# A change to a kernel

A Trainium2 kernel in raw Bass. Each change is traced through the code before it is run; then its result is given, and at the end why.

## The inputs

The reference program's inputs, by name, type and shape:

~~~text
L0_attn_x: float32 [1, 2048, 128]
L0_attn_W1: float32 [128, 512]
L0_attn_b1: float32 [512]
L0_attn_W2: float32 [128, 128]
L0_attn_b2: float32 [128]
L0_attn_gamma: float32 [128]
L0_attn_beta: float32 [128]
L0_ffn_w_gate: float32 [352, 128]
L0_ffn_w_up: float32 [352, 128]
L0_ffn_w_down: float32 [128, 352]
~~~

## The kernel

This version passes the check below. Parts that the changes do not touch are left out, as marked.

~~~python
from contextlib import ExitStack
import concourse.bass as bass
from concourse import mybir
F32 = mybir.dt.float32
BF16 = mybir.dt.bfloat16
U32 = mybir.dt.uint32
ALU = mybir.AluOpType
ACT = mybir.ActivationFunctionType
AX_X = mybir.AxisListType.X
P = 128
EPS = 1e-5
BLOCK = 16
FP4_MAX = 6.0
SCALE_MIN = 1e-12
JUST_BELOW = 1.0 - 2.0 ** -22
EXPONENT = 0x7F800000
Q_TERMS = (0, 0, 1, 1, 0, 2)
K_TERMS = (0, 1, 0, 1, 2, 0)
WIDTHS = (256,) * 6 + (128,) * 4
class Count:
    def __init__(self):
        self.n = 0
    def next(self):
        self.n += 1
        return self.n
def build(nc, x, W1, b1, W2, b2, gamma, beta, w_gate, w_up, w_down, out):
    _, S, D = x.shape
    FF = w_gate.shape[0]
    HD = 8
    CH = 512
    NCH = S // CH
    KT = S // P
    TPC = CH // P
    SLOTS = 8
    M = 4
    FEAT = 3
    PARTS = 5
    TERMS = len(Q_TERMS)
    RING = 3
    SB = 3
    LAG = 2
    WARM_UP = 5
    KEEP_WARM = {"y": 5, "xqT": 27, "gate": 2, "hqT": 22, "down": 2}
    FT = [(0, P), (P, P), (2 * P, FF - 2 * P)]
    NBF = FF // BLOCK
    NBD = D // BLOCK
# ... lines 47 to 50 left out
    STEPS = [(c, g, i) for c, w in enumerate(WIDTHS) for g in range(M * w // CH) for i in range(KT)]
    BEGIN = [STEPS.index((c, 0, 0)) for c in range(len(WIDTHS))] + [len(STEPS)]
    M_ORDER = (0, 2, 1, 3)
    def ms(c, g):
        per = CH // WIDTHS[c]
        return M_ORDER[g * per:(g + 1) * per]
    AV = [6 + c % 2 for c in range(len(WIDTHS))]
    def spare_bank(at):
        return 13 - AV[STEPS[at - LAG][0]] if at >= LAG else 7
    PREP_AT = {0: ("k", 1280), 1: ("v", 1), 3: ("k", 1792), 5: ("v", 2), 8: ("v", 3), 10: ("u", 0),
               12: ("q", 256), 14: ("u", 1), 16: ("q", 512), 18: ("u", 2), 20: ("u", 3), 22: ("q", 1024),
               24: ("q", 1536), 27: ("w2", 0), 29: ("gate", 0), 31: ("up", 0), 33: ("down", 0)}
    TAIL = KT - 1
    WIDE, DENSE = KT - 6, KT - 2
    EVEN = {"y": 3, "xqT": 7, "gate": 9, "up": 11, "hqT": 15, "down": 17}
    ODD = {"y": 18, "xqT": 22, "gate": 24, "up": 26, "hqT": 30, "down": 31}
    TILE_AT = {t: (BEGIN[t // 2 + 1], ODD if t % 2 else EVEN) for t in range(WIDE)}
# ... lines 68 to 71 left out
    JOB_AT = {at: (kind, i, None) for at, (kind, i) in PREP_AT.items()}
    for t, (base, offsets) in TILE_AT.items():
        JOB_AT |= {base + d: (kind, 0, t) for kind, d in offsets.items()}
    JOBS = [JOB_AT[at] for at in sorted(JOB_AT)]
    JOB_BANK = [spare_bank(at) for at in sorted(JOB_AT)]
    job_no = {job: k for k, job in enumerate(JOBS)}
    ACT_JOBS = [k for k, (kind, i, tile) in enumerate(JOBS)
                if kind in ("k", "q", "v", "u") or (kind == "gate" and tile is not None)]
    VEC_JOBS = [k for k in range(len(JOBS)) if k not in ACT_JOBS]
    def chunk_of(tile):
        return max(c for c in range(len(WIDTHS)) if Q0[c] <= tile * P)
    UNITS = [("k", 0, 256), ("q", 0, 256), ("k", 256, 512), ("k", 768, 512), ("k", 1280, 512), ("k", 1792, 256),
             ("q", 256, 256), ("q", 512, 512), ("q", 1024, 512), ("q", 1536, 512)]
    unit_no = {unit[:2]: n for n, unit in enumerate(UNITS)}
    with ExitStack() as ctx:
        def sb(name, shape, dt=F32):
            return ctx.enter_context(nc.sbuf_tensor(name, shape, dt))
        def sem(name):
            return ctx.enter_context(nc.semaphore(name))
        ps = ctx.enter_context(nc.psum_tensor("ps", [P, 8, CH], F32))
        ident = sb("ident", [P, P])
        mean_mat = sb("mean_mat", [P, P])
        ones_row = sb("ones_row", [1, P])
        minus_half = sb("minus_half", [P, 1])
        eps_col = sb("eps_col", [P, 1])
        zeros = sb("zeros", [P, CH], BF16)
        table_probe = sb("table_probe", [P, 1])
        x_sb = sb("x_sb", [P, KT, D])
        w1_sb = sb("w1_sb", [D, 4 * D])
        w1_qk = sb("w1_qk", [D, 2, D])
        b1_col = sb("b1_col", [P, 3])
        BV = 3 * 32
# ... lines 104 to 124 left out
        uT = sb("uT", [P, S])
        v_sb = sb("v_sb", [P, 2, TPC * D])
        v_pad = sb("v_pad", [P, KT, M, D])
        k_stack = sb("k_stack", [P, SLOTS, S], BF16)
        q_stack = sb("q_stack", [P, SLOTS, S], BF16)
# ... lines 130 to 132 left out
            def __init__(self, buffers):
                (self.stats, self.mv, self.ve, self.rstd, self.amax, self.scale, self.rscale, self.x1p,
                 self.x1, self.xn, self.magic, self.gate, self.hqT, self.x2) = buffers
        shapes = {"stats": [P, 6], "mv": [P, 3, 2], "ve": [P, 1], "rstd": [P, 3], "amax": [P, NBF],
                  "scale": [P, NBF], "rscale": [P, NBF], "x1p": [P, D], "x1": [P, D],
                  "xn": [P, FF], "magic": [P, FF], "gate": [P, FF], "hqT": [P, 3, P], "x2": [P, D]}
        ROWS = [Rows([sb(f"{name}_{k}", shape) for name, shape in shapes.items()]) for k in "ab"]
        TAIL_ROWS = [ROWS[tile % 2] for tile in range(TAIL, KT)]
        xqT = sb("xqT", [D, 2, P])
        TAIL_SMALL, TAIL_GATE, TAIL_UP = (6, 7), (0, 4), (1, 5)
        x_loaded = [sem(f"x_loaded{n}") for n in range(5)]
        zeros_ready, ident_ready, consts_ready = sem("zeros_ready"), sem("ident_ready"), sem("consts_ready")
        b1_rows_loaded, b1_made, b1_ready = sem("b1_rows_loaded"), sem("b1_made"), sem("b1_ready")
        ones_row_ready, b1_permuted = sem("ones_row_ready"), sem("b1_permuted")
        b1v_loaded, b1v_ready = sem("b1v_loaded"), sem("b1v_ready")
        w1_kq_loaded, w1_uv_loaded, w1_qk_ready = sem("w1_kq_loaded"), sem("w1_uv_loaded"), sem("w1_qk_ready")
        w_loaded, zero_row_ready, k_early_zeroed = sem("w_loaded"), sem("zero_row_ready"), sem("k_early_zeroed")
        head_mm, head_act = sem("head_mm"), sem("head_act")
        split_done = sem("split_done")
        stack_zeroed, k_rest_zeroed, q_rest_zeroed = sem("stack_zeroed"), sem("k_rest_zeroed"), sem("q_rest_zeroed")
        v_zeroed, v_padded = sem("v_zeroed"), sem("v_padded")
        stacked = [sem(f"stacked{n}") for n in range(len(UNITS))]
        stacked_by_pool = [sem(f"stacked_by_pool{n}") for n in range(2)]
        scores_ready, attn_ready = sem("scores_ready"), sem("attn_ready")
        av_done, av_taken = sem("av_done"), sem("av_taken")
        job_made, job_by_act, job_by_vec = sem("job_made"), sem("job_by_act"), sem("job_by_vec")
        w2_ready, wq_ready = sem("w2_ready"), sem("wq_ready")
        vec_order, pool_order = sem("vec_order"), sem("pool_order")
        var_ready, rstd_ready = sem("var_ready"), sem("rstd_ready")
        xq_ready, hq_ready = sem("xq_ready"), sem("hq_ready")
        tail_y, tail_xqT, tail_xqT_copied = sem("tail_y"), sem("tail_xqT"), sem("tail_xqT_copied")
        tail_gate, tail_silu, tail_up = sem("tail_gate"), sem("tail_silu"), sem("tail_up")
        tail_hqT, tail_hqT_copied, tail_down = sem("tail_hqT"), sem("tail_hqT_copied"), sem("tail_down")
        x2_ready, out_written = sem("x2_ready"), [sem(f"out_written{k}") for k in "ab"]
        HEAD = [("xT", 0, 256, 0), ("k", 0, 256, 1), ("q", 0, 256, 2), ("xT", 256, 512, 3), ("xT", 768, 512, 4),
                ("k", 256, 512, 5), ("xT", 1280, 512, 7), ("xT", 1792, 256, 0), ("v", 0, 512, 6),
                ("k", 768, 512, 7)]
        head_last = {job[3]: n for n, job in enumerate(HEAD)}
        head_no = {job[:2]: n for n, job in enumerate(HEAD)}
        X_LOADS = [(job[1], job[2]) for job in HEAD if job[0] == "xT"]
        xT_all = max(n for n, job in enumerate(HEAD) if job[0] == "xT") + 1
        W_LOADS = 9
        block = ctx.enter_context(nc.Block())
        b1_natural, b1_permuted_row, b1u_row = ROWS[1].gate, ROWS[1].magic, ROWS[1].xn
        zero_row = uT[:, 0:S // 2].bitcast(BF16)
        def zero_rows(eng, to, start, done):
            for t in range(TERMS, HD):
                eng.dma_start(to[t::8, :, start:S], zero_row[:, start:S]).then_inc(done, 16)
        def stack(eng, n, chosen=range(TERMS), by_pool=False):
            done = stacked_by_pool[n] if by_pool else stacked[n]
            kind, start, w = UNITS[n]
            to, terms = (k_stack, K_TERMS) if kind == "k" else (q_stack, Q_TERMS)
            for part in range(3):
                eng.wait_ge(split_done, 3 * n + part + 1)
                for t in (t for t in chosen if terms[t] == part):
                    eng.dma_start(to[t::8, :, start:start + w], parts[:, n % PARTS, part, 0:w]).then_inc(done, 16)
        SHARES = [((0, 2, 5, 1), (3, 4)), ((0, 5), (1, 4, 2, 3))]
        def wait_stack(eng, n):
            if n < len(SHARES):
                eng.wait_ge(stacked[n], 16 * len(SHARES[n][0]))
                eng.wait_ge(stacked_by_pool[n], 16 * len(SHARES[n][1]))
            else:
                eng.wait_ge(stacked[n], 16 * TERMS)
        def load_x(sp, n):
            tiles = slice(X_LOADS[n][0] // P, (X_LOADS[n][0] + X_LOADS[n][1]) // P)
            sp.dma_start(x_sb[:, tiles, :], x_v[:, tiles, :]).then_inc(x_loaded[n], 16)
        @block.sync
        def _(sp):
            load_x(sp, 0)
            sp.dma_start(b1_natural[0:1, 0:2 * D], b1[2 * D:4 * D].rearrange("(a n) -> a n", a=1)).then_inc(b1_rows_loaded, 16)
            sp.dma_start(b1u_row[0:1, 0:D], b1[0:D].rearrange("(a n) -> a n", a=1)).then_inc(b1_rows_loaded, 16)
            load_x(sp, 1)
            sp.wait_ge(zeros_ready, 2)
            for part in range(3):
                sp.dma_start(b1v_rows[32 * part:32 * part + 1, :],
                             b1[D:2 * D].rearrange("(a n) -> a n", a=1)).then_inc(b1v_loaded, 16)
            load_x(sp, 2)
            sp.dma_start(w1_sb[:, 0:2 * D], W1[:, 0:2 * D]).then_inc(w1_uv_loaded, 16)
            for n in range(3, len(X_LOADS)):
                load_x(sp, n)
            sp.wait_ge(stack_zeroed, 2)
            for n in range(2):
                stack(sp, n, SHARES[n][0])
            sp.wait_ge(k_early_zeroed, 1)
            stack(sp, unit_no[("k", 256)])
            sp.wait_ge(k_rest_zeroed, 32)
            stack(sp, unit_no[("k", 768)])
            sp.wait_ge(zero_row_ready, 1)
            zero_rows(sp, q_stack, 256, q_rest_zeroed)
            stack(sp, unit_no[("k", 1280)])
            stack(sp, unit_no[("k", 1792)])
            sp.wait_ge(q_rest_zeroed, 32)
            for n in range(unit_no[("q", 256)], len(UNITS)):
                stack(sp, n)
            for n in range(KT):
                sp.wait_ge(x2_ready, n + 1)
                sp.dma_start(out_v[:, n, :], ROWS[n % 2].x2[:, :]).then_inc(out_written[n % 2], 16)
            for k in range(2):
                sp.wait_ge(out_written[k], 16 * (KT // 2))
        @block.gpsimd
        def _(pool):
            order = Count()
            def link(ins):
                ins.then_inc(pool_order, 1)
                pool.wait_ge(pool_order, order.next())
            link(pool.memset(ident[:, :], 0.0))
            pool.affine_select(out=ident[:, :], in_=ident[:, :], compare_op=ALU.not_equal, fill=1.0,
                               base=0, pattern=[[-1, P]], channel_multiplier=1).then_inc(ident_ready, 1)
            pool.memset(ones_row[:, :], 1.0).then_inc(ones_row_ready, 1)
            pool.memset(k_stack[:, :, :].bitcast(F32)[:, :, 128:384], 0.0).then_inc(k_early_zeroed, 1)
            pool.memset(mean_mat[:, :], 1.0 / D)
            pool.memset(minus_half[:, :], -0.5)
            pool.memset(eps_col[:, :], EPS)
            pool.memset(beta_mat[:, :], 1.0).then_inc(consts_ready, 1)
            pool.memset(uT[:, 0:S // 2], 0.0).then_inc(zero_row_ready, 1)
            def zero_v(c):
                pool.memset(v_pad[:, c * TPC:(c + 1) * TPC, :, :], 0.0).then_inc(v_zeroed, 1)
            pool.wait_ge(b1v_loaded, 3 * 16)
            link(pool.tensor_copy(b1v_parts[:, 0, :], b1v_rows[:, :]))
            link(pool.tensor_tensor(b1v_resid[:, :], b1v_rows[:, :], b1v_parts[:, 0, :], ALU.subtract))
            link(pool.tensor_copy(b1v_parts[:, 1, :], b1v_resid[:, :]))
            link(pool.tensor_tensor(b1v_parts[:, 2, :], b1v_resid[:, :], b1v_parts[:, 1, :], ALU.subtract))
            link(pool.tensor_copy(b1v_parts[32:33, 0, :], b1v_parts[32:33, 1, :]))
            pool.tensor_copy(b1v_parts[64:65, 0, :], b1v_parts[64:65, 2, :]).then_inc(b1v_ready, 1)
            pool.wait_ge(stack_zeroed, 2)
            for n in range(2):
                stack(pool, n, SHARES[n][1], by_pool=True)
            pool.wait_ge(zero_row_ready, 1)
            zero_rows(pool, k_stack, 768, k_rest_zeroed)
            pool.wait_ge(b1v_ready, 1)
            zero_v(0)
            def pad_v(c):
                pool.wait_ge(v_zeroed, c + 1)
                if c == 0:
                    pool.wait_ge(head_act, head_no[("v", 0)] + 1)
                else:
                    pool.wait_ge(job_by_act, ACT_JOBS.index(job_no[("v", c, None)]) + 1)
                for m in range(M):
                    src = v_sb[:, c % 2, :].rearrange("p (t j n) -> p t j n", t=TPC, j=4)
                    to = v_pad[:, c * TPC:(c + 1) * TPC, m, :].rearrange("p t (j n) -> p t j n", j=4)
                    cols = slice(m * HD, (m + 1) * HD)
                    last = pool.tensor_copy(to[:, :, :, cols], src[:, :, :, cols])
                last.then_inc(v_padded, 1)
            pad_v(0)
            zero_v(1)
            loads = [(w2_sb[:, :], W2), (gamma_col[:, :], gamma.rearrange("(p a) -> p a", a=1)),
                     (beta_col[:, :], beta.rearrange("(p a) -> p a", a=1)),
                     (b2_row[:, :], b2.rearrange("(a n) -> a n", a=1))]
            for to, w in ((wgate_n, w_gate), (wup_n, w_up)):
                loads += [(to[:, 0:2, :], w[0:2 * P, :].rearrange("(t p) d -> p t d", p=P)),
                          (to[0:FT[2][1], 2, :], w[2 * P:FF, :])]
            loads.append((wdown_n[:, :], w_down))
            assert len(loads) == W_LOADS
            with nc.allow_non_contiguous_dma(reason="gamma and beta onto partitions"):
                for to, frm in loads:
                    pool.dma_start(to, frm).then_inc(w_loaded, 16)
            pad_v(1)
            zero_v(2)
            pad_v(2)
            zero_v(3)
            pad_v(3)
            var_no = Count()
            def rstd(r, which):
                pool.wait_ge(var_ready, var_no.next())
                link(pool.tensor_tensor(r.ve[:, :], r.mv[:, which, 1:2], eps_col[:, :], ALU.add))
                pool.tensor_tensor(r.rstd[:, which:which + 1], r.ve[:, :], minus_half[:, :],
                                   ALU.pow).then_inc(rstd_ready, 1)
# ... lines 300 to 305 left out
        def _(pe):
            def mm(to, lhsT, rhs, start=True, stop=True):
                return pe.matmul(to, lhsT, rhs, start=start, stop=stop, skip_group_check=True)
            def project(bank, kind, start, w):
                weights = {"u": w1_sb[:, 0:D], "q": w1_qk[:, 0, :], "k": w1_qk[:, 1, :]}[kind]
                return mm(ps[:, bank, 0:w], weights, xT[:, start:start + w])
            def project_v(bank, c):
                for i in range(TPC):
                    to = ps[:, bank, i * P:(i + 1) * P]
                    t = (c * TPC + i) * P
                    mm(to, xT[:, t:t + P], w1_sb[:, D:2 * D], start=(i == 0), stop=False)
                return mm(ps[:, bank, :], ones_bf16[:, :],
                          b1v_parts[:, 0:1, :].broadcast_to([BV, TPC, D]), start=False)
            pe.wait_ge(zeros_ready, 1)
            for _ in range(WARM_UP):
                mm(ps[:, 7, :], zeros[:, 0:P], zeros[:, :])
            pe.wait_ge(ident_ready, 1)
            pe.wait_ge(ones_row_ready, 1)
            pe.wait_ge(b1_permuted, 1)
            for i, row in enumerate((b1u_row[0:1, 0:D], b1_permuted_row[0:1, 0:D], b1_permuted_row[0:1, D:2 * D])):
                last = mm(ps[:, 6, i:i + 1], row, ones_row[0:1, 0:1])
            last.then_inc(b1_made, 1)
            before = {}
            for n, (kind, start, w, bank) in enumerate(HEAD):
                if bank in before:
                    pe.wait_ge(head_act, before[bank] + 1)
                before[bank] = n
                if kind == "xT":
                    pe.wait_ge(x_loaded[X_LOADS.index((start, w))], 16)
                    for i in range(w // P):
                        last = pe.transpose(ps[:, bank, i * P:(i + 1) * P], x_sb[:, start // P + i, :], ident[:, :])
                else:
                    pe.wait_ge(head_act, max(k for k, job in enumerate(HEAD)
                                             if job[0] == "xT" and job[1] < start + w) + 1)
                    if kind == "v":
                        pe.wait_ge(b1_ready, 1)
                        pe.wait_ge(b1v_ready, 1)
                        pe.wait_ge(w1_uv_loaded, 16)
                        last = project_v(bank, 0)
                    else:
                        pe.wait_ge(w1_qk_ready, 1 if kind == "k" else 2)
                        last = project(bank, kind, start, w)
                last.then_inc(head_mm, 1)
            pe.wait_ge(head_act, xT_all)
            def wait_stacked(c, g, i):
                if c == g == 0 and ("k", i * P) in unit_no:
                    wait_stack(pe, unit_no[("k", i * P)])
                if g == i == 0 and ("q", Q0[c]) in unit_no:
                    wait_stack(pe, unit_no[("q", Q0[c])])
            def scores(at):
                c, g, i = STEPS[at]
                w = WIDTHS[c]
                wait_stacked(c, g, i)
                for a in range(2):
# ... lines 360 to 363 left out
                    else:
                        pe.wait_ge(head_act, max(head_last[bank], head_last[bank + 1]) + 1)
                    for k, m in enumerate(ms(c, g)):
                        for half in range(2):
# ... lines 368 to 372 left out
            def times_v(at):
# ... lines 374 to 376 left out
                if c == g == 0 and i % TPC == 0:
                    pe.wait_ge(v_padded, i // TPC + 1)
                if g == i == 0:
                    wait_spare(AV[c], at + LAG)
# ... lines 381 to 388 left out
            def wait_job(k):
                if k in ACT_JOBS:
                    pe.wait_ge(job_by_act, ACT_JOBS.index(k) + 1)
                else:
                    pe.wait_ge(job_by_vec, VEC_JOBS.index(k) + 1)
            def wait_spare(bank, at):
                ks = [k for k, (a, b) in enumerate(zip(sorted(JOB_AT), JOB_BANK)) if b == bank and a < at]
                if ks:
                    wait_job(ks[-1])
                else:
                    pe.wait_ge(head_act, head_last[bank] + 1)
            def job(at):
                kind, i, tile = JOB_AT[at]
                k = job_no[(kind, i, tile)]
                bank = JOB_BANK[k]
                if k:
                    wait_job(k - 1)
                else:
                    pe.wait_ge(head_act, head_last[bank] + 1)
                if at >= BEGIN[1] + LAG:
                    pe.wait_ge(av_taken, STEPS[at - LAG][0])
                if tile is not None:
                    last = behind(kind, tile, bank)
                elif kind == "u":
                    last = project(bank, kind, i * CH, CH)
                elif kind in ("q", "k"):
                    last = project(bank, *UNITS[unit_no[(kind, i)]])
                elif kind == "v":
                    last = project_v(bank, i)
                elif kind == "w2":
                    pe.wait_ge(consts_ready, 1)
                    pe.wait_ge(w2_ready, 1)
                    mm(ps[:, bank, 0:D], mean_mat[:, :], w2_gamma[:, :])
                    mm(ps[:, bank, D:2 * D], beta_mat[:, :], w2_sb[:, :], stop=False)
                    last = mm(ps[:, bank, D:2 * D], ones_row[:, :], b2_row[:, :], start=False)
                elif kind == "down":
                    pe.wait_ge(wq_ready, 3)
                    for t, (f0, fn) in enumerate(FT):
                        last = pe.transpose(ps[0:fn, bank, t * P:(t + 1) * P], wdown_n[:, f0:f0 + fn], ident[:, :])
                else:
                    pe.wait_ge(wq_ready, 1 if kind == "gate" else 2)
                    src = wgate_n if kind == "gate" else wup_n
                    for t, (f0, fn) in enumerate(FT):
                        last = pe.transpose(ps[:, bank, f0:f0 + fn], src[0:fn, t, :], ident[0:fn, 0:fn])
                last.then_inc(job_made, 1)
            def y_of(tile, small, off):
                c = chunk_of(tile)
                z = zu[:, tile * P - Q0[c]:(tile + 1) * P - Q0[c]]
                pe.transpose(ps[:, small, off:off + P], z, ident[:, :])
                return mm(ps[:, small, off + P:off + 2 * P], z, w2_centred[:, :])
            def hqT_of(r, bank):
                for t, (f0, fn) in enumerate(FT):
                    last = pe.transpose(ps[0:fn, bank, t * P:(t + 1) * P], r.xn[:, f0:f0 + fn], ident[:, :])
                return last
            def down_of(r, small, off):
                for t, (f0, fn) in enumerate(FT):
                    last = mm(ps[:, small, off:off + D], r.hqT[0:fn, t, :], wdown_t[0:fn, t, :],
                              start=(t == 0), stop=(t == 2))
                return last
# ... lines 448 to 470 left out
            def keep_warm(piece):
                for _ in range(KEEP_WARM.get(piece, 0)):
                    mm(ps[:, 2, :], zeros[:, 0:P], zeros[:, :])
# ... lines 474 to 478 left out
            for i, r in enumerate(TAIL_ROWS):
                pe.wait_ge(xq_ready, TAIL + i + 1)
                pe.transpose(ps[:, TAIL_SMALL[i], 0:P], r.xn[:, 0:D], ident[:, :]).then_inc(tail_xqT, 1)
            keep_warm("gate")
            for i in range(KT - TAIL):
                pe.wait_ge(tail_xqT_copied, i + 1)
                mm(ps[:, TAIL_GATE[i], 0:FF], xqT[:, i, :], wgate_t[:, :]).then_inc(tail_gate, 1)
            for i in range(KT - TAIL):
                mm(ps[:, TAIL_UP[i], 0:FF], xqT[:, i, :], wup_t[:, :]).then_inc(tail_up, 1)
            keep_warm("hqT")
            for i, r in enumerate(TAIL_ROWS):
# ... lines 490 to 496 left out
        def _(act):
            def silu(to, frm, **kw):
                return act.activation(to, frm, ACT.Silu, **kw)
            act.dma_start(w1_sb[:, 2 * D:4 * D], W1[:, 2 * D:4 * D]).then_inc(w1_kq_loaded, 16)
            act.wait_ge(zeros_ready, 1)
            silu(table_probe[:, :], zeros[:, 0:1])
            def project(kind, c, bank):
                if kind == "v":
                    if c >= 2:
                        act.wait_ge(v_padded, c - 1)
                    return silu(v_sb[:, c % 2, :], ps[:, bank, :])
                if kind == "u":
                    return silu(uT[:, c * CH:(c + 1) * CH], ps[:, bank, :], bias=b1_col[:, 0:1])
                n = unit_no[(kind, c)]
                w = UNITS[n][2]
                if n >= FEAT:
                    act.wait_ge(split_done, 3 * (n - FEAT + 1))
                return silu(feat[:, n % FEAT, 0:w], ps[:, bank, 0:w],
                            bias=b1_col[:, 1:2] if kind == "q" else b1_col[:, 2:3])
            def permute_w1(i):
                src = w1_sb[:, (2 + i) * D:(3 + i) * D].rearrange("k (h s d) -> k h d s", h=2, d=HD)
                to = w1_qk[:, i, :].rearrange("k (h d s) -> k h d s", h=2, d=HD)
                act.activation(to, src, ACT.Copy).then_inc(w1_qk_ready, 1)
            act.wait_ge(w1_kq_loaded, 16)
            permute_w1(1)
            for n, (kind, start, w, bank) in enumerate(HEAD):
                act.wait_ge(head_mm, n + 1)
                if kind == "xT":
                    last = act.activation(xT[:, start:start + w], ps[:, bank, 0:w], ACT.Copy)
                else:
                    if (kind, start) == ("k", 0):
                        act.wait_ge(b1_ready, 1)
                    last = project(kind, start, bank)
                last.then_inc(head_act, 1)
                if n == 0:
                    permute_w1(0)
            def job(at):
                kind, i, tile = JOB_AT[at]
                k = job_no[(kind, i, tile)]
                if k not in ACT_JOBS:
                    return
                act.wait_ge(job_made, k + 1)
                if (kind, i) == ("u", 0):
                    act.wait_ge(k_rest_zeroed, 32)
                    act.wait_ge(q_rest_zeroed, 32)
                if tile is None:
                    project(kind, i, JOB_BANK[k]).then_inc(job_by_act, 1)
                else:
                    silu(ROWS[tile % 2].gate[:, :], ps[:, JOB_BANK[k], 0:FF]).then_inc(job_by_act, 1)
            for at in range(len(STEPS)):
                for a in range(2):
                    n = 2 * at + a
                    act.wait_ge(scores_ready, n + 1)
                    if a == 0 and at >= RING:
                        act.wait_ge(av_done, at - RING + 1)
                    b = 2 * (n % SB)
                    silu(attn[:, at % RING, a, :, :], ps[:, b:b + 2, :]).then_inc(attn_ready, 1)
                    if a == 0 and at - 1 in JOB_AT:
                        job(at - 1)
            for i in range(KT - TAIL):
                act.wait_ge(tail_xqT, i + 1)
                act.activation(xqT[:, i, :], ps[:, TAIL_SMALL[i], 0:P], ACT.Copy).then_inc(tail_xqT_copied, 1)
            for i, r in enumerate(TAIL_ROWS):
                act.wait_ge(tail_gate, i + 1)
                silu(r.gate[:, :], ps[:, TAIL_GATE[i], 0:FF]).then_inc(tail_silu, 1)
            for i, r in enumerate(TAIL_ROWS):
                act.wait_ge(tail_hqT, i + 1)
                fn = FT[2][1]
                act.activation(r.hqT[:, 0:2, :].rearrange("p t n -> p (t n)"), ps[:, TAIL_GATE[i], 0:2 * P], ACT.Copy)
                act.activation(r.hqT[0:fn, 2, :], ps[0:fn, TAIL_GATE[i], 2 * P:3 * P], ACT.Copy).then_inc(
                    tail_hqT_copied, 1)
        @block.vector
        def _(dve):
            order = Count()
            rstd_no = Count()
            def link(ins):
                ins.then_inc(vec_order, 1)
                dve.wait_ge(vec_order, order.next())
            def wait_made(kind, i, tile):
                k = job_no[(kind, i, tile)]
                dve.wait_ge(job_made, k + 1)
                return JOB_BANK[k]
            def wait_taken(kind, i, tile):
                dve.wait_ge(job_by_vec, VEC_JOBS.index(job_no[(kind, i, tile)]) + 1)
            def split(kind, start):
                n = unit_no[(kind, start)]
                w = UNITS[n][2]
                if (kind, start) in head_no:
                    dve.wait_ge(head_act, head_no[(kind, start)] + 1)
                else:
                    dve.wait_ge(job_by_act, ACT_JOBS.index(job_no[(kind, start, None)]) + 1)
                if n >= PARTS:
                    wait_stack(dve, n - PARTS)
                f, p = feat[:, n % FEAT, 0:w], parts[:, n % PARTS, :, 0:w]
                dve.tensor_copy(p[:, 0, :], f).then_inc(split_done, 1)
                dve.wait_ge(split_done, 3 * n + 1)
                link(dve.tensor_tensor(f, f, p[:, 0, :], ALU.subtract))
                dve.tensor_copy(p[:, 1, :], f).then_inc(split_done, 1)
                dve.wait_ge(split_done, 3 * n + 2)
                dve.tensor_tensor(p[:, 2, :], f, p[:, 1, :], ALU.subtract).then_inc(split_done, 1)
            class Blocks:
                def __init__(self, src, dst, nparts, nb, r):
                    def wide(t):
                        return t.unsqueeze(2).broadcast_to([nparts, nb, BLOCK])
# ... lines 601 to 606 left out
                    self.step_before = None
            def fp4(tensors, done=None):
                def each(op):
                    for t in tensors:
                        if t.step_before is not None:
                            dve.wait_ge(vec_order, t.step_before)
                        op(t).then_inc(vec_order, 1)
                        t.step_before = order.next()
                each(lambda t: dve.tensor_reduce(t.amax, t.src, AX_X, ALU.max, apply_absolute_value=True))
                each(lambda t: dve.tensor_scalar(t.scale, t.amax, 1.0 / FP4_MAX, SCALE_MIN, ALU.mult, ALU.max))
                each(lambda t: dve.reciprocal(t.rscale, t.scale))
                each(lambda t: dve.scalar_tensor_tensor(out=t.xn_blocks, in0=t.src, scalar=JUST_BELOW,
                                                        in1=t.wide_rscale, op0=ALU.mult, op1=ALU.mult))
                each(lambda t: dve.tensor_scalar(t.magic.bitcast(U32), t.xn.bitcast(U32), EXPONENT, None,
                                                 ALU.bitwise_and))
                each(lambda t: dve.tensor_scalar(t.magic, t.magic, 1.0, 1.5 * 2.0 ** 22, ALU.max, ALU.mult))
                each(lambda t: dve.tensor_tensor(t.xn, t.xn, t.magic, ALU.add))
                each(lambda t: dve.tensor_tensor(t.xn, t.xn, t.magic, ALU.subtract))
                for t in tensors:
                    dve.wait_ge(vec_order, t.step_before)
                    last = dve.tensor_tensor(t.dst, t.xn_blocks, t.wide_scale, ALU.mult)
                    if done is not None:
                        last.then_inc(done, 1)
                return last
            def take_av(c):
                w = WIDTHS[c]
                dve.wait_ge(av_done, BEGIN[c + 1])
                for tile in range(TAIL):
                    if chunk_of(tile) == c - 1:
                        dve.wait_ge(job_made, job_no[("y", 0, tile)] + 1)
                dve.scalar_tensor_tensor(out=zu[:, 0:w], in0=ps[:, AV[c], 0:w], scalar=1.0 / S,
                                         in1=uT[:, Q0[c]:Q0[c] + w], op0=ALU.mult, op1=ALU.mult).then_inc(av_taken, 1)
            def statistics(src, which, r):
                dve.bn_stats(r.stats[:, :], src)
                dve.drain()
                dve.bn_aggr(r.mv[:, which, :], r.stats[:, :]).then_inc(var_ready, 1)
            def normalise(src, to, which, r):
                return dve.tensor_scalar(to, src, r.mv[:, which, 0:1], r.rstd[:, which:which + 1],
                                         ALU.subtract, ALU.mult)
            def y_plus_x(r, y, tile):
                dve.wait_ge(rstd_ready, rstd_no.next())
                return dve.scalar_tensor_tensor(out=r.x1p[:, :], in0=y, scalar=r.rstd[:, 0:1],
                                                in1=x_sb[:, tile, :], op0=ALU.mult, op1=ALU.add)
            def quantised_x(rows):
                tensors = []
                for r in rows:
                    dve.wait_ge(rstd_ready, rstd_no.next())
                    link(normalise(r.x1p[:, :], r.x1[:, :], 1, r))
                    tensors.append(Blocks(r.x1[:, :].rearrange("p (b k) -> p b k", k=BLOCK),
                                          r.xn[:, 0:D].rearrange("p (b k) -> p b k", k=BLOCK), P, NBD, r))
                fp4(tensors, xq_ready)
            def quantised_h(rows):
                fp4([Blocks(r.gate[:, :].rearrange("p (b k) -> p b k", k=BLOCK),
                            r.xn[:, :].rearrange("p (b k) -> p b k", k=BLOCK), P, NBF, r) for r in rows], hq_ready)
            def finish(tile):
                r = ROWS[tile % 2]
                dve.wait_ge(rstd_ready, rstd_no.next())
                if tile >= 2:
                    dve.wait_ge(out_written[tile % 2], 16 * (tile // 2))
                normalise(r.x1p[:, :], r.x2[:, :], 2, r).then_inc(x2_ready, 1)
# ... lines 667 to 674 left out
            def copy_xqT(tile):
                bank = wait_made("xqT", 0, tile)
                dve.tensor_copy(xqT[:, tile % 2, :], ps[:, bank, 0:P]).then_inc(job_by_vec, 1)
            def to_quantised_h(tile):
                r = ROWS[tile % 2]
                bank = wait_made("up", 0, tile)
                dve.wait_ge(job_by_act, ACT_JOBS.index(job_no[("gate", 0, tile)]) + 1)
                dve.tensor_tensor(r.gate[:, :], r.gate[:, :], ps[:, bank, 0:FF], ALU.mult).then_inc(job_by_vec, 1)
                wait_taken("up", 0, tile)
                quantised_h([r])
            def copy_hqT(tile):
                r = ROWS[tile % 2]
                fn = FT[2][1]
                bank = wait_made("hqT", 0, tile)
                dve.tensor_copy(r.hqT[:, 0:2, :].rearrange("p t n -> p (t n)"), ps[:, bank, 0:2 * P])
                dve.tensor_copy(r.hqT[0:fn, 2, :], ps[0:fn, bank, 2 * P:3 * P]).then_inc(job_by_vec, 1)
            def to_out(tile):
                r = ROWS[tile % 2]
                bank = wait_made("down", 0, tile)
                dve.tensor_tensor(r.x1p[:, :], ps[:, bank, 0:D], r.x1[:, :], ALU.add).then_inc(job_by_vec, 1)
                wait_taken("down", 0, tile)
                statistics(r.x1p[:, :], 2, r)
                finish(tile)
            dve.memset(zeros[:, :], 0.0).then_inc(zeros_ready, 1)
            dve.memset(b1v_rows[:, :], 0.0).then_inc(zeros_ready, 1)
            dve.memset(k_stack[:, :, 0:256], 0.0).then_inc(stack_zeroed, 1)
            dve.memset(q_stack[:, :, 0:256], 0.0).then_inc(stack_zeroed, 1)
            dve.memset(ones_bf16[:, :], 1.0)
            dve.wait_ge(b1_rows_loaded, 32)
            for i in range(2):
                src = b1_natural[0:1, i * D:(i + 1) * D].rearrange("a (h s d) -> a h d s", h=2, d=HD)
                to = b1_permuted_row[0:1, i * D:(i + 1) * D].rearrange("a (h d s) -> a h d s", h=2, d=HD)
                last = dve.tensor_copy(to, src)
            last.then_inc(b1_permuted, 1)
            dve.wait_ge(b1_made, 1)
            dve.tensor_copy(b1_col[:, :], ps[:, 6, 0:3]).then_inc(b1_ready, 1)
            for start in (0, 256, 768, 1280, 1792):
                split("k", start)
                if start == 0:
                    split("q", 0)
            def quantise_rows(w):
                blocks = w[:, 0:2, :].rearrange("p t (b k) -> p (t b) k", k=BLOCK)
                link(fp4([Blocks(blocks, blocks, P, 2 * NBD, ROWS[0])]))
                fn = FT[2][1]
                blocks = w[0:fn, 2, :].rearrange("p (b k) -> p b k", k=BLOCK)
                fp4([Blocks(blocks, blocks, fn, NBD, ROWS[0])], wq_ready)
            dve.wait_ge(w_loaded, 16 * W_LOADS)
            quantise_rows(wgate_n)
            split("q", 256)
            quantise_rows(wup_n)
            split("q", 512)
            dve.wait_ge(consts_ready, 1)
            dve.tensor_scalar(w2_gamma[:, :], w2_sb[:, :], gamma_col[:, 0:1], None, ALU.mult)
# ... lines 728 to 731 left out
            split("q", 1536)
            bank = wait_made("w2", 0, None)
            dve.tensor_tensor(w2_centred[:, :], w2_gamma[:, :], ps[:, bank, 0:D], ALU.subtract)
            dve.tensor_copy(y_bias[:, :], ps[:, bank, D:2 * D]).then_inc(job_by_vec, 1)
            wait_taken("w2", 0, None)
            dve.tensor_tensor(x_sb[:, :, :], x_sb[:, :, :], y_bias[:, :].unsqueeze(1).broadcast_to([P, KT, D]),
                              ALU.add)
            bank = wait_made("gate", 0, None)
            dve.tensor_copy(wgate_t[:, :], ps[:, bank, 0:FF]).then_inc(job_by_vec, 1)
            bank = wait_made("up", 0, None)
            dve.tensor_copy(wup_t[:, :], ps[:, bank, 0:FF]).then_inc(job_by_vec, 1)
            bank = wait_made("down", 0, None)
            dve.tensor_copy(wdown_t[:, 0:2, :].rearrange("p t n -> p (t n)"), ps[:, bank, 0:2 * P])
            fn = FT[2][1]
# ... lines 746 to 781 left out
_INS = ["L0_attn_x", "L0_attn_W1", "L0_attn_b1", "L0_attn_W2", "L0_attn_b2", "L0_attn_gamma", "L0_attn_beta",
        "L0_ffn_w_gate", "L0_ffn_w_up", "L0_ffn_w_down"]
def kernel(**inputs):
# ... lines 785 to 789 left out
    for name in _INS:
        a = np.ascontiguousarray(inputs[name])
        arrays[f"in_{name}"] = a
        args.append(nc.dram_tensor(f"in_{name}", a.shape, mybir.dt.from_np(a.dtype), kind="ExternalInput").ap())
    shape = inputs["L0_attn_x"].shape
    out = nc.dram_tensor("out", shape, F32, kind="ExternalOutput").ap()
# ... lines 796 to 799 left out
~~~

## The check

Each version is built for the chip and then run in the instruction-level simulator with its race detector on. The run must end, and the outputs must be finite and agree with the reference within bounds. A version can fail by a data race, a semaphore race, a deadlock, NaN or inf, wrong values, a read of memory that it has not written, or a refusal by the build. The simulator fills memory that was never written with NaN and refuses most reads of bytes that still belong to an earlier tile. The race detector takes semaphore waits and drains, with what follows from them, as order. Queue order serves between TensorE's matmuls and transposes, except in the row-tile case below; on another engine it does not order a compute instruction's write after an earlier compute instruction's read, whatever the distance. It also counts as data races, when nothing orders them, two engines on one PSUM bank and 32-partition quadrant, reads included; two matmuls from different row tiles of one tiling mode into one bank and quadrant; and two Pool instructions in which different Q7 cores both read or both write the same 16 partitions, the cores being counted from each operand's start partition. A wait on an engine's compute instruction covers its earlier compute instructions. Most reads of SBUF or PSUM bytes last written under another tensor's name are refused, padding included.

## Change 1, to the kernel above

~~~diff
--- before.py
+++ after.py
@@ -57,9 +57,9 @@
     AV = [6 + c % 2 for c in range(len(WIDTHS))]
     def spare_bank(at):
         return 13 - AV[STEPS[at - LAG][0]] if at >= LAG else 7
-    PREP_AT = {0: ("k", 1280), 1: ("v", 1), 3: ("k", 1792), 5: ("v", 2), 8: ("v", 3), 10: ("u", 0),
-               12: ("q", 256), 14: ("u", 1), 16: ("q", 512), 18: ("u", 2), 20: ("u", 3), 22: ("q", 1024),
-               24: ("q", 1536), 27: ("w2", 0), 29: ("gate", 0), 31: ("up", 0), 33: ("down", 0)}
+    PREP_AT = {2: ("k", 1792), 4: ("v", 2), 7: ("v", 3), 10: ("u", 0), 12: ("q", 256), 14: ("u", 1), 16: ("q", 512),
+               18: ("u", 2), 20: ("u", 3), 22: ("q", 1024), 24: ("q", 1536), 27: ("w2", 0), 29: ("gate", 0),
+               31: ("up", 0), 33: ("down", 0)}
     TAIL = KT - 1
     WIDE, DENSE = KT - 6, KT - 2
     EVEN = {"y": 3, "xqT": 7, "gate": 9, "up": 11, "hqT": 15, "down": 17}
@@ -142,15 +142,15 @@
         TAIL_SMALL, TAIL_GATE, TAIL_UP = (6, 7), (0, 4), (1, 5)
         x_loaded = [sem(f"x_loaded{n}") for n in range(5)]
         zeros_ready, ident_ready, consts_ready = sem("zeros_ready"), sem("ident_ready"), sem("consts_ready")
-        b1_rows_loaded, b1_made, b1_ready = sem("b1_rows_loaded"), sem("b1_made"), sem("b1_ready")
-        ones_row_ready, b1_permuted = sem("ones_row_ready"), sem("b1_permuted")
+        b1_rows_loaded, b1_permuted, b1_made, b1_ready = (sem("b1_rows_loaded"), sem("b1_permuted"), sem("b1_made"),
+                                                          sem("b1_ready"))
         b1v_loaded, b1v_ready = sem("b1v_loaded"), sem("b1v_ready")
-        w1_kq_loaded, w1_uv_loaded, w1_qk_ready = sem("w1_kq_loaded"), sem("w1_uv_loaded"), sem("w1_qk_ready")
-        w_loaded, zero_row_ready, k_early_zeroed = sem("w_loaded"), sem("zero_row_ready"), sem("k_early_zeroed")
+        w1_kq_loaded, w1_uv_loaded, w1_k_ready = sem("w1_kq_loaded"), sem("w1_uv_loaded"), sem("w1_k_ready")
+        w1_q_ready, w_loaded = sem("w1_q_ready"), sem("w_loaded")
         head_mm, head_act = sem("head_mm"), sem("head_act")
         split_done = sem("split_done")
-        stack_zeroed, k_rest_zeroed, q_rest_zeroed = sem("stack_zeroed"), sem("k_rest_zeroed"), sem("q_rest_zeroed")
-        v_zeroed, v_padded = sem("v_zeroed"), sem("v_padded")
+        stack_zeroed, v_zeroed_early, v_zeroed, v_padded = (sem("stack_zeroed"), sem("v_zeroed_early"), sem("v_zeroed"),
+                                                            sem("v_padded"))
         stacked = [sem(f"stacked{n}") for n in range(len(UNITS))]
         stacked_by_pool = [sem(f"stacked_by_pool{n}") for n in range(2)]
         scores_ready, attn_ready = sem("scores_ready"), sem("attn_ready")
@@ -166,18 +166,19 @@
         x2_ready, out_written = sem("x2_ready"), [sem(f"out_written{k}") for k in "ab"]
         HEAD = [("xT", 0, 256, 0), ("k", 0, 256, 1), ("q", 0, 256, 2), ("xT", 256, 512, 3), ("xT", 768, 512, 4),
                 ("k", 256, 512, 5), ("xT", 1280, 512, 7), ("xT", 1792, 256, 0), ("v", 0, 512, 6),
-                ("k", 768, 512, 7)]
+                ("k", 768, 512, 7), ("v", 512, 512, 6), ("k", 1280, 512, 7)]
         head_last = {job[3]: n for n, job in enumerate(HEAD)}
         head_no = {job[:2]: n for n, job in enumerate(HEAD)}
         X_LOADS = [(job[1], job[2]) for job in HEAD if job[0] == "xT"]
         xT_all = max(n for n, job in enumerate(HEAD) if job[0] == "xT") + 1
         W_LOADS = 9
         block = ctx.enter_context(nc.Block())
-        b1_natural, b1_permuted_row, b1u_row = ROWS[1].gate, ROWS[1].magic, ROWS[1].xn
-        zero_row = uT[:, 0:S // 2].bitcast(BF16)
-        def zero_rows(eng, to, start, done):
+        b1_rows, b1_rows_by_feature = ROWS[1].gate[0:4, 0:D], ROWS[1].magic[0:4, 0:D]
+        def zero_rows(eng, n):
+            kind, start, w = UNITS[n]
+            to = k_stack if kind == "k" else q_stack
             for t in range(TERMS, HD):
-                eng.dma_start(to[t::8, :, start:S], zero_row[:, start:S]).then_inc(done, 16)
+                eng.dma_start(to[t::8, :, start:start + w], zeros[:, 0:w]).then_inc(stacked[n], 16)
         def stack(eng, n, chosen=range(TERMS), by_pool=False):
             done = stacked_by_pool[n] if by_pool else stacked[n]
             kind, start, w = UNITS[n]
@@ -192,37 +193,35 @@
                 eng.wait_ge(stacked[n], 16 * len(SHARES[n][0]))
                 eng.wait_ge(stacked_by_pool[n], 16 * len(SHARES[n][1]))
             else:
-                eng.wait_ge(stacked[n], 16 * TERMS)
+                eng.wait_ge(stacked[n], 16 * HD)
+        def w1_by_feature(i):
+            src = w1_sb[:, (2 + i) * D:(3 + i) * D].rearrange("k (h s d) -> k h d s", h=2, d=HD)
+            return w1_qk[:, i, :].rearrange("k (h d s) -> k h d s", h=2, d=HD), src
         def load_x(sp, n):
             tiles = slice(X_LOADS[n][0] // P, (X_LOADS[n][0] + X_LOADS[n][1]) // P)
             sp.dma_start(x_sb[:, tiles, :], x_v[:, tiles, :]).then_inc(x_loaded[n], 16)
         @block.sync
         def _(sp):
             load_x(sp, 0)
-            sp.dma_start(b1_natural[0:1, 0:2 * D], b1[2 * D:4 * D].rearrange("(a n) -> a n", a=1)).then_inc(b1_rows_loaded, 16)
-            sp.dma_start(b1u_row[0:1, 0:D], b1[0:D].rearrange("(a n) -> a n", a=1)).then_inc(b1_rows_loaded, 16)
+            sp.dma_start(b1_rows, b1.rearrange("(a n) -> a n", a=4)).then_inc(b1_rows_loaded, 16)
             load_x(sp, 1)
+            load_x(sp, 2)
             sp.wait_ge(zeros_ready, 2)
             for part in range(3):
                 sp.dma_start(b1v_rows[32 * part:32 * part + 1, :],
                              b1[D:2 * D].rearrange("(a n) -> a n", a=1)).then_inc(b1v_loaded, 16)
-            load_x(sp, 2)
-            sp.dma_start(w1_sb[:, 0:2 * D], W1[:, 0:2 * D]).then_inc(w1_uv_loaded, 16)
             for n in range(3, len(X_LOADS)):
                 load_x(sp, n)
+            zero_rows(sp, unit_no[("k", 256)])
             sp.wait_ge(stack_zeroed, 2)
             for n in range(2):
                 stack(sp, n, SHARES[n][0])
-            sp.wait_ge(k_early_zeroed, 1)
             stack(sp, unit_no[("k", 256)])
-            sp.wait_ge(k_rest_zeroed, 32)
-            stack(sp, unit_no[("k", 768)])
-            sp.wait_ge(zero_row_ready, 1)
-            zero_rows(sp, q_stack, 256, q_rest_zeroed)
-            stack(sp, unit_no[("k", 1280)])
-            stack(sp, unit_no[("k", 1792)])
-            sp.wait_ge(q_rest_zeroed, 32)
+            for start in (768, 1280, 1792):
+                zero_rows(sp, unit_no[("k", start)])
+                stack(sp, unit_no[("k", start)])
             for n in range(unit_no[("q", 256)], len(UNITS)):
+                zero_rows(sp, n)
                 stack(sp, n)
             for n in range(KT):
                 sp.wait_ge(x2_ready, n + 1)
@@ -238,15 +237,12 @@
             link(pool.memset(ident[:, :], 0.0))
             pool.affine_select(out=ident[:, :], in_=ident[:, :], compare_op=ALU.not_equal, fill=1.0,
                                base=0, pattern=[[-1, P]], channel_multiplier=1).then_inc(ident_ready, 1)
-            pool.memset(ones_row[:, :], 1.0).then_inc(ones_row_ready, 1)
-            pool.memset(k_stack[:, :, :].bitcast(F32)[:, :, 128:384], 0.0).then_inc(k_early_zeroed, 1)
+            pool.memset(v_pad[:, 0:TPC, :, :], 0.0).then_inc(v_zeroed_early, 1)
+            pool.memset(ones_row[:, :], 1.0)
             pool.memset(mean_mat[:, :], 1.0 / D)
             pool.memset(minus_half[:, :], -0.5)
             pool.memset(eps_col[:, :], EPS)
             pool.memset(beta_mat[:, :], 1.0).then_inc(consts_ready, 1)
-            pool.memset(uT[:, 0:S // 2], 0.0).then_inc(zero_row_ready, 1)
-            def zero_v(c):
-                pool.memset(v_pad[:, c * TPC:(c + 1) * TPC, :, :], 0.0).then_inc(v_zeroed, 1)
             pool.wait_ge(b1v_loaded, 3 * 16)
             link(pool.tensor_copy(b1v_parts[:, 0, :], b1v_rows[:, :]))
             link(pool.tensor_tensor(b1v_resid[:, :], b1v_rows[:, :], b1v_parts[:, 0, :], ALU.subtract))
@@ -257,14 +253,13 @@
             pool.wait_ge(stack_zeroed, 2)
             for n in range(2):
                 stack(pool, n, SHARES[n][1], by_pool=True)
-            pool.wait_ge(zero_row_ready, 1)
-            zero_rows(pool, k_stack, 768, k_rest_zeroed)
-            pool.wait_ge(b1v_ready, 1)
-            zero_v(0)
             def pad_v(c):
-                pool.wait_ge(v_zeroed, c + 1)
-                if c == 0:
-                    pool.wait_ge(head_act, head_no[("v", 0)] + 1)
+                if c:
+                    pool.wait_ge(v_zeroed, c)
+                else:
+                    pool.wait_ge(v_zeroed_early, 1)
+                if ("v", c * CH) in head_no:
+                    pool.wait_ge(head_act, head_no[("v", c * CH)] + 1)
                 else:
                     pool.wait_ge(job_by_act, ACT_JOBS.index(job_no[("v", c, None)]) + 1)
                 for m in range(M):
@@ -274,7 +269,6 @@
                     last = pool.tensor_copy(to[:, :, :, cols], src[:, :, :, cols])
                 last.then_inc(v_padded, 1)
             pad_v(0)
-            zero_v(1)
             loads = [(w2_sb[:, :], W2), (gamma_col[:, :], gamma.rearrange("(p a) -> p a", a=1)),
                      (beta_col[:, :], beta.rearrange("(p a) -> p a", a=1)),
                      (b2_row[:, :], b2.rearrange("(a n) -> a n", a=1))]
@@ -287,9 +281,7 @@
                 for to, frm in loads:
                     pool.dma_start(to, frm).then_inc(w_loaded, 16)
             pad_v(1)
-            zero_v(2)
             pad_v(2)
-            zero_v(3)
             pad_v(3)
             var_no = Count()
             def rstd(r, which):
@@ -320,11 +312,6 @@
             for _ in range(WARM_UP):
                 mm(ps[:, 7, :], zeros[:, 0:P], zeros[:, :])
             pe.wait_ge(ident_ready, 1)
-            pe.wait_ge(ones_row_ready, 1)
-            pe.wait_ge(b1_permuted, 1)
-            for i, row in enumerate((b1u_row[0:1, 0:D], b1_permuted_row[0:1, 0:D], b1_permuted_row[0:1, D:2 * D])):
-                last = mm(ps[:, 6, i:i + 1], row, ones_row[0:1, 0:1])
-            last.then_inc(b1_made, 1)
             before = {}
             for n, (kind, start, w, bank) in enumerate(HEAD):
                 if bank in before:
@@ -338,14 +325,19 @@
                     pe.wait_ge(head_act, max(k for k, job in enumerate(HEAD)
                                              if job[0] == "xT" and job[1] < start + w) + 1)
                     if kind == "v":
-                        pe.wait_ge(b1_ready, 1)
+                        pe.wait_ge(b1_ready, 2)
                         pe.wait_ge(b1v_ready, 1)
                         pe.wait_ge(w1_uv_loaded, 16)
-                        last = project_v(bank, 0)
+                        last = project_v(bank, start // CH)
                     else:
-                        pe.wait_ge(w1_qk_ready, 1 if kind == "k" else 2)
+                        pe.wait_ge(w1_k_ready if kind == "k" else w1_q_ready, 1)
                         last = project(bank, kind, start, w)
                 last.then_inc(head_mm, 1)
+                if n == 0:
+                    pe.wait_ge(b1_permuted, 1)
+                    mm(ps[:, 6, 0:4], b1_rows_by_feature, ident[0:4, 0:4]).then_inc(b1_made, 1)
+                elif (kind, start) == ("q", 0):
+                    mm(ps[:, 6, 4:8], b1_rows, ident[0:4, 0:4]).then_inc(b1_made, 1)
             pe.wait_ge(head_act, xT_all)
             def wait_stacked(c, g, i):
                 if c == g == 0 and ("k", i * P) in unit_no:
@@ -498,6 +490,7 @@
             def silu(to, frm, **kw):
                 return act.activation(to, frm, ACT.Silu, **kw)
             act.dma_start(w1_sb[:, 2 * D:4 * D], W1[:, 2 * D:4 * D]).then_inc(w1_kq_loaded, 16)
+            act.dma_start(w1_sb[:, 0:2 * D], W1[:, 0:2 * D]).then_inc(w1_uv_loaded, 16)
             act.wait_ge(zeros_ready, 1)
             silu(table_probe[:, :], zeros[:, 0:1])
             def project(kind, c, bank):
@@ -513,12 +506,6 @@
                     act.wait_ge(split_done, 3 * (n - FEAT + 1))
                 return silu(feat[:, n % FEAT, 0:w], ps[:, bank, 0:w],
                             bias=b1_col[:, 1:2] if kind == "q" else b1_col[:, 2:3])
-            def permute_w1(i):
-                src = w1_sb[:, (2 + i) * D:(3 + i) * D].rearrange("k (h s d) -> k h d s", h=2, d=HD)
-                to = w1_qk[:, i, :].rearrange("k (h d s) -> k h d s", h=2, d=HD)
-                act.activation(to, src, ACT.Copy).then_inc(w1_qk_ready, 1)
-            act.wait_ge(w1_kq_loaded, 16)
-            permute_w1(1)
             for n, (kind, start, w, bank) in enumerate(HEAD):
                 act.wait_ge(head_mm, n + 1)
                 if kind == "xT":
@@ -526,19 +513,17 @@
                 else:
                     if (kind, start) == ("k", 0):
                         act.wait_ge(b1_ready, 1)
-                    last = project(kind, start, bank)
+                    last = project(kind, start // CH if kind == "v" else start, bank)
                 last.then_inc(head_act, 1)
                 if n == 0:
-                    permute_w1(0)
+                    act.wait_ge(w1_kq_loaded, 16)
+                    act.activation(*w1_by_feature(0), ACT.Copy).then_inc(w1_q_ready, 1)
             def job(at):
                 kind, i, tile = JOB_AT[at]
                 k = job_no[(kind, i, tile)]
                 if k not in ACT_JOBS:
                     return
                 act.wait_ge(job_made, k + 1)
-                if (kind, i) == ("u", 0):
-                    act.wait_ge(k_rest_zeroed, 32)
-                    act.wait_ge(q_rest_zeroed, 32)
                 if tile is None:
                     project(kind, i, JOB_BANK[k]).then_inc(job_by_act, 1)
                 else:
@@ -700,24 +685,32 @@
             dve.memset(k_stack[:, :, 0:256], 0.0).then_inc(stack_zeroed, 1)
             dve.memset(q_stack[:, :, 0:256], 0.0).then_inc(stack_zeroed, 1)
             dve.memset(ones_bf16[:, :], 1.0)
-            dve.wait_ge(b1_rows_loaded, 32)
-            for i in range(2):
-                src = b1_natural[0:1, i * D:(i + 1) * D].rearrange("a (h s d) -> a h d s", h=2, d=HD)
-                to = b1_permuted_row[0:1, i * D:(i + 1) * D].rearrange("a (h d s) -> a h d s", h=2, d=HD)
-                last = dve.tensor_copy(to, src)
-            last.then_inc(b1_permuted, 1)
+            dve.wait_ge(b1_rows_loaded, 16)
+            dve.tensor_copy(b1_rows_by_feature.rearrange("a (h d s) -> a h d s", h=2, d=HD),
+                            b1_rows.rearrange("a (h s d) -> a h d s", h=2, d=HD)).then_inc(b1_permuted, 1)
+            dve.wait_ge(w1_kq_loaded, 16)
+            dve.tensor_copy(*w1_by_feature(1)).then_inc(w1_k_ready, 1)
             dve.wait_ge(b1_made, 1)
-            dve.tensor_copy(b1_col[:, :], ps[:, 6, 0:3]).then_inc(b1_ready, 1)
-            for start in (0, 256, 768, 1280, 1792):
-                split("k", start)
-                if start == 0:
-                    split("q", 0)
+            dve.tensor_copy(b1_col[:, 1:3], ps[:, 6, 2:4]).then_inc(b1_ready, 1)
+            def zero_v(c):
+                dve.memset(v_pad[:, c * TPC:(c + 1) * TPC, :, :], 0.0).then_inc(v_zeroed, 1)
+            split("k", 0)
+            split("q", 0)
+            dve.wait_ge(b1_made, 2)
+            dve.tensor_copy(b1_col[:, 0:1], ps[:, 6, 4:5]).then_inc(b1_ready, 1)
+            split("k", 256)
+            split("k", 768)
+            zero_v(1)
+            split("k", 1280)
+            zero_v(2)
             def quantise_rows(w):
                 blocks = w[:, 0:2, :].rearrange("p t (b k) -> p (t b) k", k=BLOCK)
                 link(fp4([Blocks(blocks, blocks, P, 2 * NBD, ROWS[0])]))
                 fn = FT[2][1]
                 blocks = w[0:fn, 2, :].rearrange("p (b k) -> p b k", k=BLOCK)
                 fp4([Blocks(blocks, blocks, fn, NBD, ROWS[0])], wq_ready)
+            split("k", 1792)
+            zero_v(3)
             dve.wait_ge(w_loaded, 16 * W_LOADS)
             quantise_rows(wgate_n)
             split("q", 256)
~~~

### Trace

1. The hunks in order.
 - `PREP_AT`: drops ("k",1280) and ("v",1), and moves ("k",1792) to 2, ("v",2) to 4, ("v",3) to 7.
 - Semaphores: `ones_row_ready`, `zero_row_ready` and the `*_rest_zeroed` and `k_early_zeroed` ones go; `w1_k_ready`, `w1_q_ready`, `v_zeroed_early` come.
 - `HEAD`: gains ("v",512) in bank 6 and ("k",1280) in bank 7.
 - b1 views: `b1_rows` in ROWS[1].gate and `b1_rows_by_feature` in ROWS[1].magic, four partitions each.
 - `zero_rows`: per unit, source `zeros`, counted on `stacked[n]`; `wait_stack` wants 16*HD.
 - SP: one b1 DMA, per-unit zero rows, no w1 load.
 - Pool: early memset of v_pad chunk 0, no uT or k_stack memset, new waits in `pad_v`.
 - PE: b1 matmuls of K=4 into bank 6, columns 0:4 after head job 0 and 4:8 after ("q",0).
 - ACT: loads w1 u/v columns and permutes only q of w1.
 - DVE: permutes b1 and k of w1, copies b1_col in two parts, zeroes v_pad chunks 1 to 3.

2. `PREP_AT` and banks. At step 2, `spare_bank(2)` = 13 - AV[0] = 13 - 6 = 7. Job 0 waits `head_act >= head_last[bank] + 1`; `head_last[7]` is 11, so 12, the whole head. `wait_spare(6, 2)` finds no bank-6 job and waits 10 + 1 = 11, which covers ("v",512). Later jobs chain through `wait_job(k - 1)`. This closes.

3. Head additions. Job 10, ("v",512), bank 6: `before[6]` = 8, so head_act >= 9. Job 11, bank 7: `before[7]` = 9, so head_act >= 10. ACT calls `project("v", 1, 6)` and writes v_sb[:,1]; c=2 later waits v_padded 1. Can ACT stall on feat? Unit 4 needs split_done >= 6, units 0 and 1; unit 5 needs 9. DVE splits units 0,1,2,3,4,5 in that order, and none of its first splits waits on a later head job. No cycle appears.

4. Zero rows. For unit 2 (k,256,512), `to[t::8, :, 256:768]` has 16 x 8 x 512 elements, and `zeros[:, 0:512]` has 128 x 512, both BF16. Two zero DMAs and six stack DMAs make 8 x 16 = 128 = 16*HD. Rows t = 0..7 cover all 128 partitions, so no unwritten row stays in units 2 to 9. Units 0 and 1 keep memsets and SHARES. SP waits `zeros_ready` 2 before the first zero DMA. Every wait on these counts is for the full total, so a mix of completions cannot satisfy one early.

5. Removed ACT waits for uT: were they needed elsewhere? They protected uT as the zero source; nothing reads uT as zeros any more, and the zero DMAs read `zeros`. Closed by `zeros[:, 0:w]`.

6. Pool. `ones_row` is now read only in job "w2", after `consts_ready`, whose memset is later on the same engine. Chunk 0 of v_pad: memset, then `v_zeroed_early` 1. The removed `pool.wait_ge(b1v_ready, 1)` also separated the [64:65] copy, run from core 0, from later full-height Pool work. The next such work is pad_v(0), which waits head_act 9; head job 8 on PE waits `b1v_ready` 1. The order survives. Chunks 1..3: DVE's v_zeroed 1, 2, 3 match `pool.wait_ge(v_zeroed, c)`.

7. b1 values. Row order u, v, q, k. lhsT is [4, D] and rhs is ident[0:4, 0:4], so column j is row j. Columns 2:4 are q and k by feature, going to b1_col 1:3; column 4 is plain u, going to b1_col 0. Uses in `project` agree. ACT's u bias is read long after head job 8, which PE issues after `b1_ready` 2. The values hold.

8. w1 permutes. k comes from DVE after `w1_kq_loaded`, then `w1_k_ready`; q from ACT, then `w1_q_ready`. PE waits the right one for each kind. The u/v columns are guarded by `w1_uv_loaded` before head job 8, and u jobs follow on PE.

9. Bank 6 between the two b1 matmuls. First: `mm(ps[:, 6, 0:4], ...).then_inc(b1_made, 1)`. DVE: `dve.wait_ge(b1_made, 1)` then `dve.tensor_copy(b1_col[:, 1:3], ps[:, 6, 2:4]).then_inc(b1_ready, 1)`. Second PE write: `mm(ps[:, 6, 4:8], b1_rows, ident[0:4, 0:4])`, after head job 2. Is the second write ordered after the DVE read?
 PE waits between the two matmuls:
 - job 1 (k, bank 1): head_act >= 1 and `w1_k_ready` 1;
 - job 2 (q, bank 2, first use): head_act >= 1 and `w1_q_ready` 1.
 `w1_k_ready` is raised by the DVE w1 copy, which stands before `dve.wait_ge(b1_made, 1)`; a wait covers earlier instructions, not the later b1_col copy. head_act 1 is ACT's xT copy of job 0. `w1_q_ready` is ACT's activation straight after it, behind `w1_kq_loaded`; ACT meets `b1_ready` only at n = 1, after that activation. So none of the PE waits carries the b1_col copy.

10. Does the disjointness of columns save it? The write is columns 4:8 and the read 2:4, on all 128 output partitions. The Trainium skill's PSUM page states that a TensorE write and a VectorE read in the same bank and quadrant collide even at different addresses, and the check counts that as a data race. PE can run jobs 1 and 2 and the second matmul while DVE is still on its small copy.

11. The other bank-6 meetings. DVE's copy of ps[:,6,4:5] follows b1_made 2, and PE's next bank-6 write, head job 8, waits `b1_ready` 2, so those are ordered. The first b1 matmul precedes any reader. Only the pair in step 9 is open.

12. Deadlock glance. b1_permuted needs only the b1 DMA; job 1 needs w1_k_ready, before DVE's b1_made wait; DVE's b1_made 2 needs job 2, which needs ACT's job 0 only. No cycle. PE's left-out lines (parts of scores and times_v among them) run after the head and cannot add order here.

13. Weighing. Shapes, counts, values and initialisation hold. The open pair in bank 6, the DVE read of columns 2:4 against the PE write of 4:8, has no ordering wait on any path and lies early in the run. The forecast is a data race of the PSUM bank kind.

Verdict before the run: it fails with a data race (chance of passing: 5 in 100).

### Result

The version failed with a data race.

~~~text
PsumBankConflict: PSUM bank conflict (core 0): PE WRITE(ps) and the earlier DVE READ(ps) both use PSUM bank 6, partitions 0-31, and nothing orders them: the earlier instruction is DVE instruction #8 and engine PE is only synchronized with DVE instructions through #7.
Prior Instruction I-8335 : DVE TensorCopy wait:S[b1_made]>=1 out=[dt.float32@b1_col_set+1:[[3, 128], [1, 2]]] in=[dt.float32@ps_set+3074:[[4096, 128], [1, 2]]]  update:S[b1_ready]++1
Current Instruction I-480 :  PE Matmult out=[dt.float32@ps_set+3076:[[4096, 128], [1, 4]]] in=[dt.float32@ident_set:[[128, 4], [1, 4]], dt.float32@gate_b_set:[[352, 4], [1, 128]]] start_tensor_calc=True stop_tensor_calc=True tile_size=(32, 128) tile_position=(0, 0)  update:S[b1_made]++1
~~~

## Trying a fix

Step 9 found it. DVE #8 (I-8335) is the read of `ps[:, 6, 2:4]`; #7 is the w1 copy raising `w1_k_ready`. I-480 is PE's write of columns 4:8. PE needs a wait for `b1_ready` 1 directly before that write.

~~~diff
--- before.py
+++ after.py
@@ -338,4 +338,5 @@
                     mm(ps[:, 6, 0:4], b1_rows_by_feature, ident[0:4, 0:4]).then_inc(b1_made, 1)
                 elif (kind, start) == ("q", 0):
+                    pe.wait_ge(b1_ready, 1)
                     mm(ps[:, 6, 4:8], b1_rows, ident[0:4, 0:4]).then_inc(b1_made, 1)
             pe.wait_ge(head_act, xT_all)
~~~

The wait carries DVE's first b1_col copy, so the write to bank 6 follows the read. No cycle arises: that copy needs only `b1_made` 1, the b1 rows and w1, all supplied before this point. `b1_ready` still ends at 2, which head job 8 awaits after `b1_made` 2, so no count changes. The remaining risk is a second fault hidden in the large change, such as the zero-row DMAs or `v_pad`; the trace's counts there hold. Chance of passing: 88 in 100.

The patched version passed the check.

The run confirms that the added wait closes the bank 6 pair and that the rest passes the check; the patched version was not run on a chip. It cures the fault. It gives up only the overlap of DVE's first `b1_col` copy with PE's second b1 matmul and the PE work queued behind it. Another mend, which was not run, is to write that matmul to bank 5, holding head job 5 until its result is read.

## Why change 1 failed

The rule that decides the case, one PSUM bank and quadrant for one engine at a time, is in the PSUM page and the check. Before the change, PE wrote all three columns ahead of the single copy, and head job 8, the next writer of the bank, waited for `b1_ready` 1.

On a chip the PSUM page measures such an overlap as a collision error with wrong data read; whether these two overlap in time is not run.

The trace in hindsight. The forecast was right, by the right cause. Step 9 decided it, and step 10 rightly refused the disjoint columns.

Step 12 is false in "which needs ACT's job 0 only": head job 2 also waits `w1_q_ready` 1, and on the PE queue stands behind job 1's `w1_k_ready` 1. Both rest on `w1_kq_loaded`, so there is still no cycle. The other recounted numbers hold: 12 and 11 for `head_act`, 6 and 9 for `split_done`, 128 for `stacked`.

The patched version, which keeps the per-unit zero rows and the lengthened head, settles those doubts for the simulator.

To carry over. When one PSUM write is split into two in the same bank, with a reader on another engine started after the first, list the waits before the second write and check that one is raised by that read or by a later compute instruction of its engine, or by something that already follows from such a wait or a drain; disjoint columns do not help.
